# A change to a kernel

A Trainium2 kernel in raw Bass. Each change is traced through the code before it is run; then its result is given, and at the end why.

## The inputs

From the reference program:

~~~python
kernel_name = 'mk_dlrm_tower_d1_rec_r8_83f2f5'
~~~

The reference program's inputs, by name, type and shape:

~~~text
dense_ctx: float32 [1024, 16]
ids: int32 [1024, 39]
tbl_0: float32 [1000, 16]
tbl_1: float32 [12500, 16]
tbl_2: float32 [1250, 16]
tbl_3: float32 [125000, 16]
tbl_4: float32 [12500, 16]
tbl_5: float32 [1250, 16]
tbl_6: float32 [1250, 16]
tbl_7: float32 [125000, 16]
tbl_8: float32 [1000, 16]
tbl_9: float32 [1000, 16]
tbl_10: float32 [12500, 16]
tbl_11: float32 [1000, 16]
tbl_12: float32 [1250, 16]
tbl_13: float32 [1000, 16]
tbl_14: float32 [125000, 16]
tbl_15: float32 [1250, 16]
tbl_16: float32 [125000, 16]
tbl_17: float32 [125000, 16]
tbl_18: float32 [1250, 16]
tbl_19: float32 [125000, 16]
tbl_20: float32 [1250, 16]
tbl_21: float32 [1250, 16]
tbl_22: float32 [1250, 16]
tbl_23: float32 [12500, 16]
tbl_24: float32 [125000, 16]
tbl_25: float32 [125000, 16]
tbl_26: float32 [1250, 16]
tbl_27: float32 [1250, 16]
tbl_28: float32 [12500, 16]
tbl_29: float32 [12500, 16]
tbl_30: float32 [1000, 16]
tbl_31: float32 [125000, 16]
tbl_32: float32 [12500, 16]
tbl_33: float32 [1000, 16]
tbl_34: float32 [1250, 16]
tbl_35: float32 [12500, 16]
tbl_36: float32 [1250, 16]
tbl_37: float32 [1250, 16]
tbl_38: float32 [125000, 16]
W_top1: float32 [272, 512]
b_top1: float32 [512]
W_top2: float32 [512, 256]
b_top2: float32 [256]
W_top3: float32 [256, 1]
L0_rec_W0: float32 [1521, 128]
L0_rec_W1: float32 [2496, 128]
L0_rec_W2: float32 [2496, 128]
L0_rec_b0: float32 [128]
L0_rec_b1: float32 [128]
L0_rec_b2: float32 [128]
~~~

## The kernel

This version passes the check below. Lines that stand in the diff are not repeated here, as marked.

~~~python
from contextlib import ExitStack
import concourse.bass as bass
from concourse import mybir
F32 = mybir.dt.float32
F32R = mybir.dt.float32r
I32 = mybir.dt.int32
U32 = mybir.dt.uint32
ALU = mybir.AluOpType
ACT = mybir.ActivationFunctionType
P = 128
B, F, D = 1024, 39, 16
L, H = 128, 64
DENSE = 16
# ... lines 14 to 21 stand in the diff
P0 = SPT * F
T0 = -(-SHIFTS // SPT)
# ... lines 24 to 58 stand in the diff
    first_jobs, chunk_jobs, PER = plan()
    n1, n0 = len(layer_jobs(1)), len(layer_jobs(0))
    jobs1, jobs0, jobs2 = chunk_jobs[:n1], chunk_jobs[n1:n1 + n0], chunk_jobs[n1 + n0:]
    x_dram = nc.dram_tensor("x_rows", (XROWS, COLS), F32, kind="Internal").ap()
    with ExitStack() as ctx:
        def sb(name, shape, dt=F32):
            return ctx.enter_context(nc.sbuf_tensor(name, shape, dt))
        def pb(name):
            return ctx.enter_context(nc.psum_tensor(name, [P, CH], F32))
        def sem(name):
            return ctx.enter_context(nc.semaphore(name))
        ids_all = sb("ids_all", [P, BLOCKS * F], I32)
        ids_now = sb("ids_now", [P, F], I32)
        emb = sb("emb", [P, F * D])
        x_t = sb("x_t", [F, D * P])
        ident = sb("ident", [P, P])
# ... lines 75 to 120 stand in the diff
        ident_made = sem("ident_made")
        ids_copied = sem("ids_copied")
        emb_in = sem("emb_in")
        t_made = sem("t_made")
        t_copied = sem("t_copied")
# ... lines 126 to 137 stand in the diff
        r01_used = sem("r01_used")
        r2_made = sem("r2_made")
        r2_used = sem("r2_used")
        folded = sem("folded")
        top_in = sem("top_in")
        ps_m_made = sem("ps_m_made")
        ps_m_read = sem("ps_m_read")
# ... lines 145 to 160 stand in the diff
        def blocks(eng, body):
            with eng.Fori(0, BLOCKS - 1) as i:
                body(i, False)
            body(BLOCKS - 1, True)
        def x_cols(row0, dims, c):
            return bass.AP(x_dram.tensor, c * CH + row0 * COLS,
                           [[s * COLS, n] for s, n in dims] + [[1, CH]])
        block = ctx.enter_context(nc.Block())
        @block.sync
# ... lines 170 to 183 stand in the diff
            def store_x(i):
                wait_apart(sp, t_copied, QS * (i + 1))
                cols = bass.AP(x_dram.tensor, i * (D * P), [[COLS, F], [1, D * P]])
                again = bass.AP(x_dram.tensor, i * (D * P) + F * COLS, [[COLS, XROWS - F], [1, D * P]])
                sp.dma_start(cols, x_t[:]).then_inc(x_stored, 16)
                sp.dma_start(again, x_t[0:XROWS - F, :]).then_inc(x_stored, 16)
            def load_shift(c):
                for j in range(SPT):
                    rows = slice(j * F, (j + 1) * F)
                    sp.dma_start(x_self[rows], x_cols(0, [[1, F]], c)).then_inc(x_self_in, 16)
                    sp.dma_start(x_shift[rows], x_cols(j, [[1, F], [SPT, T0]], c)).then_inc(x_self_in, 16)
            def load_pair(g, c):
                t = g * GT
                for odd in range(2):
                    sp.dma_start(x_pair[odd * H:(odd + 1) * H, t:t + GT, :],
                                 x_cols(2 * t + odd, [[0, H], [2, GT]], c)).then_inc(x_pair_in[g], 16)
# ... lines 200 to 205 stand in the diff
                wait_made(sp, j, None)
            def body(i, last):
                for q in range(QS):
                    c = i * QS + q
                    end = last and q == QS - 1
                    if q == QS - 1 and not last:
                        wait_apart(sp, x_stored, 32 * (i + 2))
                    if not end:
                        load_shift(c + 1)
                    if q == 2 and not last:
                        store_x(i + 1)
                    if not end:
                        for g, j in enumerate(jobs2):
                            wait_made(sp, j, c)
                            if g == 0:
                                for j0 in jobs0:
                                    wait_made(sp, j0, c)
                            load_pair(g, c + 1)
            blocks(sp, body)
            wait_made(sp, jobs2[-1], CHUNKS - 1)
            wait_made(sp, jobs2[-2], CHUNKS - 1)
            for k in range(2):
                sp.dma_start(wt1[:, k, :], w_top1[k * P:(k + 1) * P, :]).then_inc(top_in, 16)
            sp.dma_start(wt1[0:DENSE, 2, :], w_top1[2 * P:, :]).then_inc(top_in, 16)
            sp.dma_start(wt2, w_top2.rearrange("(k p) n -> p k n", p=P)).then_inc(top_in, 16)
            sp.dma_start(wt3, w_top3).then_inc(top_in, 16)
            sp.dma_start(bt1, b_top1).then_inc(top_in, 16)
            sp.dma_start(bt2, b_top2).then_inc(top_in, 16)
            sp.wait_ge(ps_m_read, 2 * (M1 + M2) // P + 2)
            sp.dma_start(out.rearrange("b o -> o b"), y_sb).then_inc(out_stored, 16)
            sp.wait_ge(out_stored, 16)
        @block.gpsimd
        def _(pool):
            nc.gpsimd.memset(ident[:], 0.0).then_inc(ident_zero, 1)
            pool.wait_ge(ident_zero, 1)
            nc.gpsimd.affine_select(out=ident[:], in_=ident[:], compare_op=ALU.not_equal, fill=1.0, base=0,
                                    pattern=[[-1, P]], channel_multiplier=1).then_inc(ident_made, 1)
            pool.sem_inc(r01_used, 1)
            pool.sem_inc(r2_used, 1)
            pool.wait_ge(ids_in, 16)
            def next_ids(i):
                if not (type(i) is int and i == 0):
# ... lines 248 to 320 stand in the diff
                nc.scalar.activation(h[H:P, :], ps[layer][0:H, :], ACT.Relu,
                                     bias=bias[layer][0:H, :]).then_inc(h_made[layer], 1)
            def relu_direct0(c):
                act.wait_ge(r01_used, c + 1)
                nc.scalar.activation(r01[0:H, :], ps[0][H:P, :], ACT.Relu,
                                     bias=bias[0][H:P, :]).then_inc(ps_free[0], 1)
            def relu2(c):
                wait_used(act, jobs2[-1], c)
                act.wait_ge(r2_used, c + 1)
                nc.scalar.activation(r2[:], ps[2][:], ACT.Relu, bias=bias[2][:]).then_inc(r2_made, 1)
# ... lines 331 to 340 stand in the diff
                    end = last and q == QS - 1
# ... lines 342 to 374 stand in the diff
                                     ACT.Copy).then_inc(ps_m_read, 1)
# ... lines 376 to 445 stand in the diff
                rows = emb[:].rearrange("p (f d) -> p d f", d=D)
                for k in range(QS):
# ... lines 448 to 506 stand in the diff
            for half_b in range(2):
# ... lines 508 to 514 stand in the diff
            for half_b in range(2):
                pe.wait_ge(ps_m_read, max(n - 1, 2 * M1 // P + (half_b + 1) * (M2 // P)))
                for k in range(M2 // P):
                    mm = nc.tensor.matmul(ps_m[n % 2][0:1, :], wt3[:, k:k + 1], hid2[half_b][:, k, :],
                                          start=k == 0, stop=k == M2 // P - 1)
                mm.then_inc(ps_m_made, 1)
                n += 1
def pair_rows():
    import numpy as np
    a = np.full((T0, SPT, F), -1)
    b = np.full((T0, SPT, F), -1)
    for t in range(T0):
        for j in range(SPT):
            s = t * SPT + j
            if s < SHIFTS:
                for f in range(F):
                    g = (f + s) % F
                    a[t, j, f] = f * F + g
                    if s:
                        b[t, j, f] = g * F + f
    return a, b
def kernel(**inputs):
    import numpy as np
    import concourse.bacc as bacc
    from concourse.bass_utils import run_bass_kernel_spmd
    nc = bacc.Bacc("TRN2", target_bir_lowering=False, num_devices=1)
    arrays = {}
    def give(name, a):
        a = np.ascontiguousarray(a)
        arrays[name] = a
        return nc.dram_tensor(name, a.shape, mybir.dt.from_np(a.dtype), kind="ExternalInput").ap()
    w0 = np.asarray(inputs["L0_rec_W0"])
    w0 = np.concatenate([w0, np.zeros((1, L), w0.dtype)])
    pairs = [w0[rows].transpose(1, 2, 0, 3).reshape(P0, T0, L) for rows in pair_rows()]
    args = [
        give("ids", np.asarray(inputs["ids"])),
        [give(f"tbl_{f}", np.asarray(inputs[f"tbl_{f}"])) for f in range(F)],
        give("dense_t", np.asarray(inputs["dense_ctx"]).T),
        give("w_top1", np.asarray(inputs["W_top1"])),
        give("b_top1", np.asarray(inputs["b_top1"]).reshape(M1 // P, P).T),
        give("w_top2", np.asarray(inputs["W_top2"])),
        give("b_top2", np.asarray(inputs["b_top2"]).reshape(M2 // P, P).T),
        give("w_top3", np.asarray(inputs["W_top3"]).reshape(M2 // P, P).T),
        give("w0a", pairs[0]),
        give("w0b", pairs[1]),
        give("w1", np.asarray(inputs["L0_rec_W1"])),
        give("w2", np.asarray(inputs["L0_rec_W2"])),
        give("b0", np.asarray(inputs["L0_rec_b0"])),
        give("b1", np.asarray(inputs["L0_rec_b1"])),
        give("b2", np.asarray(inputs["L0_rec_b2"])),
    ]
    out = nc.dram_tensor("y", (B, 1), F32, kind="ExternalOutput").ap()
    cin_tower(nc, *args, out)
    r = run_bass_kernel_spmd(nc, [arrays], core_ids=[0])
    return r.results[0]["y"]
~~~

## The check

Each version is built for the chip and then run in the instruction-level simulator with its race detector on. The run must end, and the outputs must be finite and agree with the reference within bounds. A version can fail by a data race, a semaphore race, a deadlock, NaN or inf, wrong values, a read of memory that it has not written, or a refusal by the build. The simulator fills memory that was never written with NaN and refuses most reads of bytes that still belong to an earlier tile. The race detector takes semaphore waits and drains, with what follows from them, as order. Queue order serves between TensorE's matmuls and transposes, except in the row-tile case below; on another engine it does not order a compute instruction's write after an earlier compute instruction's read, whatever the distance. It also counts as data races, when nothing orders them, two engines on one PSUM bank and 32-partition quadrant, reads included; two matmuls from different row tiles of one tiling mode into one bank and quadrant; and two Pool instructions in which different Q7 cores both read or both write the same 16 partitions, the cores being counted from each operand's start partition. A wait on an engine's compute instruction covers its earlier compute instructions. Most reads of SBUF or PSUM bytes last written under another tensor's name are refused, padding included.

## Change 1, to the kernel above

~~~diff
--- before.py
+++ after.py
@@ -14,8 +14,9 @@
 COLS = B * D
 BLOCKS = B // P
 CH = 512
-DPC = CH // P
-QS = D // DPC
+QS = 4
+BC = P // QS
+DPT = CH // P
 CHUNKS = BLOCKS * QS
 SHIFTS = (F + 1) // 2
 SPT = P // F
@@ -24,35 +25,38 @@
 T1 = -(-F // 2)
 XROWS = 2 * T0 * SPT + F
 XROWS = F + SPT * T0
-GT = 4
+GT = 2
 M1, M2 = 512, 256
+NAT, DVE_LO, POOL_LO = range(3)
+H_PSUM = False
+LAG = 1
+EARLY = 1
+RING = (4, 2, 2)
 class Job:
-    def __init__(self, layer, t0, n, split):
-        self.layer, self.t0, self.n, self.split = layer, t0, n, split
+    def __init__(self, layer, t0, n, kind):
+        self.layer, self.t0, self.n, self.kind = layer, t0, n, kind
+        self.split = kind != NAT
         self.parts = P0 if layer == 0 else P
-SPLIT = {(1, 1), (1, 3), (2, 1), (2, 3)}
+KINDS = {0: "NDNN", 1: "NDNPNDNPDN", 2: "NDNPNDNPDN"}
 def layer_jobs(layer):
     tiles = T0 if layer == 0 else T1
-    return [Job(layer, t, min(GT, tiles - t), (layer, t // GT) in SPLIT) for t in range(0, tiles, GT)]
-NATIVE_RING, SPLIT_RING = 2, 2
-EARLY = 1
+    return [Job(layer, t, min(GT, tiles - t), "NDP".index(KINDS[layer][t // GT])) for t in range(0, tiles, GT)]
 def plan():
     first, chunk = layer_jobs(0), layer_jobs(1) + layer_jobs(0) + layer_jobs(2)
-    start = {}
-    for kind in (False, True):
-        start[kind] = 0
+    per = []
+    for kind in (NAT, DVE_LO, POOL_LO):
+        n = 0
         for j in first:
-            if j.split == kind:
-                j.n_before = start[kind]
-                start[kind] += 1
-    per = {}
-    for kind in (False, True):
-        per[kind] = 0
+            if j.kind == kind:
+                j.n_before = n
+                n += 1
+        start = n
         for j in chunk:
-            if j.split == kind:
-                j.n_before = start[kind] + per[kind]
-                per[kind] += 1
-    assert per[False] % NATIVE_RING == 0 and per[True] % SPLIT_RING == 0
+            if j.kind == kind:
+                j.n_before = n
+                n += 1
+        per.append(n - start)
+        assert per[kind] * QS % RING[kind] == 0
     return first, chunk, per
 def cin_tower(nc, ids, tables, dense_t, w_top1, b_top1, w_top2, b_top2, w_top3,
               w0a, w0b, w1, w2, b0, b1, b2, out):
@@ -75,46 +79,52 @@
         x_self = sb("x_self", [P0, CH])
         x_shift = sb("x_shift", [P0, T0, CH])
         x_pair = sb("x_pair", [P, T1, CH])
-        h1 = sb("h1", [P, CH])
-        h2 = sb("h2", [P, CH])
-        z_nat = [sb(f"z_nat{i}", [P, GT, CH]) for i in range(NATIVE_RING)]
-        z_raw = [sb(f"z_raw{i}", [P, GT, CH]) for i in range(SPLIT_RING)]
-        z_hi = [sb(f"z_hi{i}", [P, GT, CH], F32R) for i in range(SPLIT_RING)]
-        z_lo = [sb(f"z_lo{i}", [P, GT, CH], F32R) for i in range(SPLIT_RING)]
+        kinds = (NAT, DVE_LO, POOL_LO)
+        z = [[sb(f"z{k}_{i}", [P, GT, CH]) for i in range(RING[k])] for k in kinds]
+        z_hi, z_lo = ([[sb(f"z{k}_{part}{i}", [P, GT, CH], F32R) for i in range(RING[k] if k else 0)]
+                       for k in kinds] for part in ("hi", "lo"))
         r01 = sb("r01", [P, CH])
         r2 = sb("r2", [P, CH])
-        acc01 = sb("acc01", [P, CH])
-        acc2 = sb("acc2", [P, CH])
-        half = sb("half", [P, 2, CH // 2])
+        fold = sb("fold", [P, CH])
         sum01 = sb("sum01", [P, B])
         sum2 = sb("sum2", [P, B])
         dense = sb("dense", [DENSE, B])
         bias = [sb(f"bias{i}", [P, 1]) for i in range(3)]
-        w0_sb = sb("w0_sb", [P0, T0, L])
-        w_sb = [w0_sb, sb("w1_sb", [P, T1, L]), sb("w2_sb", [P, T1, L])]
-        slot = {}
-        for j in layer_jobs(0) + layer_jobs(1) + layer_jobs(2):
+        all_jobs = layer_jobs(0) + layer_jobs(1) + layer_jobs(2)
+        w_at, s_at, n_nat, n_split = {}, {}, 0, 0
+        for j in all_jobs:
             if j.split:
-                for t in range(j.t0, j.t0 + j.n):
-                    slot[j.layer, t] = len(slot)
-        w_hi = sb("w_hi", [P, len(slot), L], F32R)
-        w_lo = sb("w_lo", [P, len(slot), L], F32R)
+                s_at[j.layer, j.t0] = n_split
+                n_split += j.n
+            else:
+                w_at[j.layer, j.t0] = n_nat
+                n_nat += j.n
+        w_nat = sb("w_nat", [P, n_nat, L])
+        w_hi = sb("w_hi", [P, n_split, L], F32R)
+        w_lo = sb("w_lo", [P, n_split, L], F32R)
+        stage = x_pair[:].rearrange("p t (a l) -> p (t a) l", l=L)
+        w0_a, w0_b = stage[0:P0, 0:T0, :], stage[0:P0, T0:2 * T0, :]
+        w_raw = stage[:, 2 * T0:2 * T0 + n_split, :]
+        def w_dst(j):
+            return w_raw[:, s_at[j.layer, j.t0]:][:, 0:j.n, :] if j.split else w_nat[:, w_at[j.layer, j.t0]:][:, 0:j.n, :]
         wt1 = x_pair[:, 0:3, :]
         wt2 = x_pair[:, 3:5, :].rearrange("p a (k n) -> p (a k) n", n=M2)
         wt3 = x_pair[:, 5, 0:M2 // P]
         bt1 = x_pair[:, 6, 0:M1 // P]
         bt2 = x_pair[:, 6, 8:8 + M2 // P]
-        hid1 = [z_nat[0], z_nat[1]]
-        hid2 = [z_raw[0], z_raw[1]]
+        hid1 = [z[NAT][0:2], z[NAT][2:4]]
+        hid2 = z[DVE_LO]
         y_sb = x_pair[0:1, 7:9, :].rearrange("p a n -> p (a n)")
+        h1, h2 = (pb("h1"), pb("h2")) if H_PSUM else (sb("h1", [P, CH]), sb("h2", [P, CH]))
         ps = [pb("ps_layer0"), pb("ps_layer1"), pb("ps_layer2")]
         ps_t = [pb("ps_t0"), pb("ps_t1")]
-        ps_m = [pb("ps_m0"), pb("ps_m1")]
+        ps_m = ps_t
         ids_in = sem("ids_in")
         small_in = sem("small_in")
         w0_in = sem("w0_in")
         w_in = sem("w_in")
         w0_made = sem("w0_made")
+        pads_zero = sem("pads_zero")
         w_hi_made = sem("w_hi_made")
         w_split_made = sem("w_split_made")
         ident_zero = sem("ident_zero")
@@ -126,12 +136,10 @@
         x_stored = sem("x_stored")
         x_self_in = sem("x_self_in")
         x_pair_in = [sem(f"x_pair_in{g}") for g in range(n1)]
-        nat_made = sem("nat_made")
-        nat_used = sem("nat_used")
-        raw_made = sem("raw_made")
-        hi_made = sem("hi_made")
-        lo_made = sem("lo_made")
-        pair_used = sem("pair_used")
+        z_made = [sem(f"z_made{k}") for k in kinds]
+        hi_made = [sem(f"hi_made{k}") for k in kinds]
+        lo_made = [sem(f"lo_made{k}") for k in kinds]
+        z_used = [sem(f"z_used{k}") for k in kinds]
         h_made = [sem("h1_made"), sem("h2_made")]
         ps0_free = sem("ps0_free")
         r01_made = sem("r01_made")
@@ -145,16 +153,18 @@
         out_stored = sem("out_stored")
         ps_free = [ps0_free, r01_made, r2_made]
         passed = {nc.sync: sem("sp_passed"), nc.gpsimd: sem("pool_passed"), nc.tensor: sem("pe_passed")}
+        W_DMAS = 2 * (n1 + 1)
         def place(job, c):
             absent = job.layer == 2 and type(c) is int and c == CHUNKS - 1
-            return job.n_before - absent * sum(j.split == job.split for j in jobs0)
+            return job.n_before - absent * sum(j.kind == job.kind for j in jobs0)
         def count(job, c):
-            return place(job, c) + 1 if c is None else c * PER[job.split] + place(job, c) + 1
+            return place(job, c) + 1 if c is None else c * PER[job.kind] + place(job, c) + 1
+        def ring(job, c, q):
+            return (place(job, c) + (0 if c is None else q * PER[job.kind])) % RING[job.kind]
         def wait_made(eng, job, c):
-            wait_apart(eng, raw_made if job.split else nat_made, count(job, c))
+            wait_apart(eng, z_made[job.kind], count(job, c))
         def wait_used(eng, job, c):
-            ring = SPLIT_RING if job.split else NATIVE_RING
-            eng.wait_ge(pair_used if job.split else nat_used, count(job, c) + ring)
+            eng.wait_ge(z_used[job.kind], count(job, c) + RING[job.kind])
         def wait_apart(eng, s, value):
             eng.wait_ge(s, value)
             eng.sem_inc(passed[eng], 1)
@@ -170,14 +180,14 @@
         def _(sp):
             sp.dma_start(ids_all[:].rearrange("p (a f) -> p a f", f=F),
                          ids.rearrange("(a p) f -> p a f", p=P)).then_inc(ids_in, 16)
-            sp.dma_start(w0_sb[:], w0a).then_inc(w0_in, 16)
-            sp.dma_start(z_raw[0][0:P0].rearrange("p a n -> p (a n)")[:, 0:T0 * L],
-                         w0b.rearrange("p t l -> p (t l)")).then_inc(w0_in, 16)
-            for w, dst in ((w1, w_sb[1]), (w2, w_sb[2])):
-                full = F // 2
-                sp.dma_start(dst[:, 0:full, :],
-                             w[0:full * P, :].rearrange("(t p) l -> p t l", p=P)).then_inc(w_in, 16)
-                sp.dma_start(dst[0:H, full, :], w[full * P:F * H, :]).then_inc(w_in, 16)
+            sp.dma_start(w0_a, w0a).then_inc(w0_in, 16)
+            sp.dma_start(w0_b, w0b).then_inc(w0_in, 16)
+            for w, jobs in ((w1, layer_jobs(1)), (w2, layer_jobs(2))):
+                for j in jobs:
+                    full = min(j.n, F // 2 - j.t0)
+                    sp.dma_start(w_dst(j)[:, 0:full, :], w[j.t0 * P:(j.t0 + full) * P, :].rearrange(
+                        "(t p) l -> p t l", p=P)).then_inc(w_in, 16)
+                sp.dma_start(w_dst(j)[0:H, full, :], w[(T1 - 1) * P:F * H, :]).then_inc(w_in, 16)
             for i, b in enumerate((b0, b1, b2)):
                 sp.dma_start(bias[i][:], b.rearrange("(p o) -> p o", o=1)).then_inc(small_in, 16)
             sp.dma_start(dense[:], dense_t).then_inc(small_in, 16)
@@ -200,6 +210,7 @@
             store_x(0)
             sp.wait_ge(x_stored, 32)
             load_shift(0)
+            sp.wait_ge(w_split_made, 1)
             for g in range(n1):
                 load_pair(g, 0)
             for j in first_jobs:
@@ -248,73 +259,88 @@
                     wait_apart(pool, emb_in, 16 * F * i)
                 nc.gpsimd.tensor_copy(ids_now[:], ids_all[:, bass.ds(i * F, F)]).then_inc(ids_copied, 1)
                 wait_apart(pool, ids_copied, i + 1)
-            def gather(f0, f1):
-                for f in range(f0, f1):
+            def gather(fields):
+                for f in fields:
                     nc.gpsimd.indirect_dma_start(
                         out=emb[:, f * D:(f + 1) * D], out_offset=None, in_=tables[f],
                         in_offset=bass.IndirectOffsetOnAxis(ap=ids_now[:, f:f + 1].bitcast(U32), axis=0),
                     ).then_inc(emb_in, 16)
             next_ids(0)
-            gather(0, F)
+            gather(range(F))
             pool.wait_ge(t_made, QS)
             next_ids(1)
-            gather(0, F // 2)
-            def add(acc, r, q, made, used, c):
+            gather(range(F // 2))
+            def sum_dims(which, total, r, made, used, c):
                 wait_apart(pool, made, c + 2)
-                if q == 0:
-                    nc.gpsimd.tensor_copy(acc[:], r[:]).then_inc(used, 1)
-                else:
-                    nc.gpsimd.tensor_tensor(acc[:], acc[:], r[:], ALU.add).then_inc(used, 1)
+                n, level = CH // 2, 0
+                nc.gpsimd.tensor_tensor(fold[:, 0:n], r[:, 0:n], r[:, n:2 * n], ALU.add).then_inc(used, 1)
                 wait_apart(pool, used, c + 2)
-            def body(i, last):
+                at = 0
+                while n > 2 * BC:
+                    n //= 2
+                    nc.gpsimd.tensor_tensor(fold[:, at + 2 * n:at + 3 * n], fold[:, at:at + n],
+                                            fold[:, at + n:at + 2 * n], ALU.add).then_inc(folded, 1)
+                    at, level = at + 2 * n, level + 1
+                    wait_apart(pool, folded, c * 6 + which * 3 + level)
+                nc.gpsimd.tensor_tensor(total[:, bass.ds(c * BC, BC)], fold[:, at:at + BC],
+                                        fold[:, at + BC:at + 2 * BC], ALU.add).then_inc(folded, 1)
+                wait_apart(pool, folded, c * 6 + which * 3 + 3)
+            def lo(j, c, q):
+                k = ring(j, c, q)
+                pool.wait_ge(hi_made[POOL_LO], count(j, c))
+                nc.gpsimd.tensor_tensor(z_lo[POOL_LO][k][0:j.parts, 0:j.n, :], z[POOL_LO][k][0:j.parts, 0:j.n, :],
+                                        z_hi[POOL_LO][k][0:j.parts, 0:j.n, :].bitcast(F32),
+                                        ALU.subtract).then_inc(lo_made[POOL_LO], 1)
+            share = [range(F * n // QS, F * (n + 1) // QS) for n in (2, 3, 0, 1)]
+            def body(i, last, last_gather):
                 for q in range(QS):
                     c = i * QS + q
-                    add(acc01, r01, q, r01_made, r01_used, c)
-                    if not last:
-                        if q == 0:
-                            gather(F // 2, F)
-                        if q == 2:
-                            wait_apart(pool, t_made, QS * (i + 2))
-                    add(acc2, r2, q, r2_made, r2_used, c)
-                for n, (acc, total) in enumerate(((acc01, sum01), (acc2, sum2))):
-                    nc.gpsimd.tensor_tensor(half[:, n, :], acc[:, 0:CH // 2], acc[:, CH // 2:CH],
-                                            ALU.add).then_inc(folded, 1)
-                pool.wait_ge(folded, 4 * i + 2)
-                for n, (acc, total) in enumerate(((acc01, sum01), (acc2, sum2))):
-                    nc.gpsimd.tensor_tensor(total[:, bass.ds(i * P, P)], half[:, n, 0:P], half[:, n, P:2 * P],
-                                            ALU.add).then_inc(folded, 1)
+                    end = last and q == QS - 1
+                    gathers = [] if last_gather and (q >= 2 or last) else list(share[q])
+                    if q == 2 and gathers:
+                        wait_apart(pool, t_made, QS * (i + 2))
+                        next_ids(i + 2)
+                    los = [j for j in chunk_jobs if j.kind == POOL_LO and not (end and j.layer == 0)]
+                    each = -(-len(gathers) // max(1, len(los) - 1))
+                    for n, j in enumerate(los):
+                        if j.layer == 2 and (n == 0 or los[n - 1].layer != 2):
+                            sum_dims(0, sum01, r01, r01_made, r01_used, c)
+                        lo(j, c, q)
+                        gather(gathers[:each])
+                        gathers = gathers[each:]
+                    gather(gathers)
+                    if not los:
+                        sum_dims(0, sum01, r01, r01_made, r01_used, c)
+                    sum_dims(1, sum2, r2, r2_made, r2_used, c)
             with pool.Fori(0, BLOCKS - 2) as i:
-                body(i, False)
-                next_ids(i + 2)
-                gather(0, F // 2)
-            body(BLOCKS - 2, False)
-            body(BLOCKS - 1, True)
+                body(i, False, False)
+            body(BLOCKS - 2, False, True)
+            body(BLOCKS - 1, True, True)
         @block.scalar
         def _(act):
             for free in ps_free:
                 act.sem_inc(free, 1)
             act.wait_ge(w0_made, 2)
-            act.wait_ge(w_in, 64)
-            for (layer, t), s in slot.items():
-                rows = P0 if layer == 0 else P
-                last_w = nc.scalar.activation(w_hi[0:rows, s, :], w_sb[layer][0:rows, t, :], ACT.Copy)
-            last_w.then_inc(w_hi_made, 1)
+            act.wait_ge(w_in, W_DMAS * 16)
+            nc.scalar.activation(w_hi[:], w_raw, ACT.Copy).then_inc(w_hi_made, 1)
             act.wait_ge(small_in, 64)
             def copy_x(i):
                 if type(i) is not int:
                     act.wait_ge(x_stored, 32 * i)
                 for k in range(QS):
                     act.wait_ge(t_made, QS * i + k + 1)
-                    nc.scalar.activation(x_t[:, k * CH:(k + 1) * CH], ps_t[k % 2][0:F, :],
+                    rows = x_t[:].rearrange("f (q d b) -> f d q b", q=QS, d=D)
+                    nc.scalar.activation(rows[:, k * DPT:(k + 1) * DPT],
+                                         ps_t[k % 2][0:F, :].rearrange("f (d q b) -> f d q b", q=QS, b=BC),
                                          ACT.Copy).then_inc(t_copied, 1)
-            def split_hi(job, c):
+            def split_hi(job, c, q):
                 if job.split:
-                    n = count(job, c)
-                    act.wait_ge(raw_made, n)
-                    act.wait_ge(pair_used, n)
-                    k = place(job, c) % SPLIT_RING
-                    nc.scalar.activation(z_hi[k][0:job.parts, 0:job.n, :], z_raw[k][0:job.parts, 0:job.n, :],
-                                         ACT.Copy).then_inc(hi_made, 1)
+                    n, kind = count(job, c), job.kind
+                    act.wait_ge(z_made[kind], n)
+                    act.wait_ge(z_used[kind], n)
+                    k = ring(job, c, q)
+                    nc.scalar.activation(z_hi[kind][k][0:job.parts, 0:job.n, :], z[kind][k][0:job.parts, 0:job.n, :],
+                                         ACT.Copy).then_inc(hi_made[kind], 1)
             def relu_h(layer, h, last_job, c):
                 wait_used(act, last_job, c)
                 nc.scalar.activation(h[0:H, :], ps[layer][0:H, :], ACT.Relu, bias=bias[layer][0:H, :])
@@ -331,10 +357,10 @@
             early = [j for j in jobs1 if j.split][:EARLY]
             copy_x(0)
             for j in first_jobs:
-                split_hi(j, None)
+                split_hi(j, None, 0)
             relu_h(0, h1, first_jobs[-1], None)
             for j in early:
-                split_hi(j, 0)
+                split_hi(j, 0, 0)
             def body(i, last):
                 for q in range(QS):
                     c = i * QS + q
@@ -342,33 +368,38 @@
                     relu_direct0(c)
                     for j in jobs1:
                         if j not in early:
-                            split_hi(j, c)
+                            split_hi(j, c, q)
                     if not end:
                         for j in jobs0:
-                            split_hi(j, c)
+                            split_hi(j, c, q)
                     relu_h(1, h2, jobs1[-1], c)
                     nc.scalar.activation(r01[H:P, :], ps[1][H:P, :], ACT.Relu,
                                          bias=bias[1][H:P, :]).then_inc(r01_made, 1)
                     for g, j in enumerate(jobs2):
-                        split_hi(j, c)
-                        if g == 2 and not end:
+                        split_hi(j, c, q)
+                        if g == len(jobs2) // 2 and not end:
                             relu_h(0, h1, jobs0[-1], c)
                     if not end:
                         for j in early:
-                            split_hi(j, c + 1)
+                            split_hi(j, c + 1, q + 1)
                     relu2(c)
                     if q == 1 and not last:
                         copy_x(i + 1)
             blocks(act, body)
             act.wait_ge(top_in, 7 * 16)
             n = 0
-            for hid, b, ms in ((hid1, bt1, M1 // P), (hid2, bt2, M2 // P)):
-                for half_b in range(2):
-                    for m in range(ms):
-                        act.wait_ge(ps_m_made, n + 1)
-                        nc.scalar.activation(hid[half_b][:, m, :], ps_m[n % 2][:], ACT.Relu,
-                                             bias=b[:, m:m + 1]).then_inc(ps_m_read, 1)
-                        n += 1
+            for half_b in range(2):
+                for m in range(M1 // P):
+                    act.wait_ge(ps_m_made, n + 1)
+                    nc.scalar.activation(hid1[half_b][m // 2][:, m % 2, :], ps_m[n % 2][:], ACT.Relu,
+                                         bias=bt1[:, m:m + 1]).then_inc(ps_m_read, 1)
+                    n += 1
+            for half_b in range(2):
+                for m in range(M2 // P):
+                    act.wait_ge(ps_m_made, n + 1)
+                    nc.scalar.activation(hid2[half_b][:, m, :], ps_m[n % 2][:], ACT.Relu,
+                                         bias=bt2[:, m:m + 1]).then_inc(ps_m_read, 1)
+                    n += 1
             for half_b in range(2):
                 act.wait_ge(ps_m_made, n + 1)
                 nc.scalar.activation(y_sb[:, half_b * CH:(half_b + 1) * CH], ps_m[n % 2][0:1, :],
@@ -376,70 +407,70 @@
                 n += 1
         @block.vector
         def _(dve):
-            dve.sem_inc(lo_made, SPLIT_RING)
-            nc.vector.memset(w_sb[1][H:P, T1 - 1, :], 0.0)
-            nc.vector.memset(w_sb[2][H:P, T1 - 1, :], 0.0).then_inc(w0_made, 1)
+            dve.sem_inc(lo_made[DVE_LO], RING[DVE_LO])
+            dve.sem_inc(lo_made[POOL_LO], RING[POOL_LO])
+            nc.vector.memset(w_dst(jobs1[-1])[H:P, jobs1[-1].n - 1, :], 0.0)
+            pads = nc.vector.memset(w_dst(jobs2[-1])[H:P, jobs2[-1].n - 1, :], 0.0)
+            for j in first_jobs:
+                if j.split:
+                    pads = nc.vector.memset(w_dst(j)[96:P], 0.0)
+            pads.then_inc(pads_zero, 1)
+            dve.wait_ge(pads_zero, 1)
             dve.wait_ge(w0_in, 32)
-            nc.vector.tensor_tensor(w0_sb[:].rearrange("p t l -> p (t l)"), w0_sb[:].rearrange("p t l -> p (t l)"),
-                                    z_raw[0][0:P0].rearrange("p a n -> p (a n)")[:, 0:T0 * L],
-                                    ALU.add).then_inc(w0_made, 1)
+            for j in first_jobs:
+                w0_sum = nc.vector.tensor_tensor(w_dst(j)[0:P0], w0_a[:, j.t0:j.t0 + j.n, :],
+                                                 w0_b[:, j.t0:j.t0 + j.n, :], ALU.add)
+            w0_sum.then_inc(w0_made, 2)
             dve.wait_ge(w_hi_made, 1)
-            for (layer, t), s in slot.items():
-                rows = P0 if layer == 0 else P
-                last_w = nc.vector.tensor_tensor(w_lo[0:rows, s, :], w_sb[layer][0:rows, t, :],
-                                                 w_hi[0:rows, s, :].bitcast(F32), ALU.subtract)
-            last_w.then_inc(w_split_made, 1)
-            def product(job, c, x, h):
-                n = count(job, c)
-                k = place(job, c)
+            nc.vector.tensor_tensor(w_lo[:], w_raw, w_hi[:].bitcast(F32), ALU.subtract).then_inc(w_split_made, 1)
+            def product(job, c, q, x, h):
+                n, k = count(job, c), ring(job, c, q)
                 if job.split:
-                    dst, made = z_raw[k % SPLIT_RING], raw_made
-                    dve.wait_ge(lo_made, n)
+                    dve.wait_ge(lo_made[job.kind], n)
                 else:
-                    dst, made = z_nat[k % NATIVE_RING], nat_made
-                    dve.wait_ge(nat_used, n)
+                    dve.wait_ge(z_used[NAT], n)
                 rows = job.parts
-                nc.vector.tensor_tensor(dst[0:rows, 0:job.n, :], x,
+                nc.vector.tensor_tensor(z[job.kind][k][0:rows, 0:job.n, :], x,
                                         h.rearrange("p (o n) -> p o n", o=1).broadcast_to([rows, job.n, CH]),
-                                        ALU.mult).then_inc(made, 1)
-            def split_lo(job, c):
-                dve.wait_ge(hi_made, count(job, c))
-                k = place(job, c) % SPLIT_RING
-                rows = job.parts
-                nc.vector.tensor_tensor(z_lo[k][0:rows, 0:job.n, :], z_raw[k][0:rows, 0:job.n, :],
-                                        z_hi[k][0:rows, 0:job.n, :].bitcast(F32),
-                                        ALU.subtract).then_inc(lo_made, 1)
-            def layer(jobs, c, chunk_of_x, h, wait_x):
-                pending = None
+                                        ALU.mult).then_inc(z_made[job.kind], 1)
+            def split_lo(job, c, q):
+                dve.wait_ge(hi_made[DVE_LO], count(job, c))
+                k, rows = ring(job, c, q), job.parts
+                nc.vector.tensor_tensor(z_lo[DVE_LO][k][0:rows, 0:job.n, :], z[DVE_LO][k][0:rows, 0:job.n, :],
+                                        z_hi[DVE_LO][k][0:rows, 0:job.n, :].bitcast(F32),
+                                        ALU.subtract).then_inc(lo_made[DVE_LO], 1)
+            def layer(jobs, c, q, h, wait_x):
+                pending = []
                 for g, j in enumerate(jobs):
                     wait_x(g)
                     x = x_shift[:, j.t0:j.t0 + j.n, :] if j.layer == 0 else x_pair[:, j.t0:j.t0 + j.n, :]
-                    product(j, c, x, h)
-                    if pending is not None:
-                        split_lo(pending, c)
-                    pending = j if j.split else None
-                if pending is not None:
-                    split_lo(pending, c)
-            def layer0(jobs, c, chunk):
+                    product(j, c, q, x, h)
+                    if j.kind == DVE_LO:
+                        pending.append((g, j))
+                    if pending and pending[0][0] <= g - LAG:
+                        split_lo(pending.pop(0)[1], c, q)
+                for _, j in pending:
+                    split_lo(j, c, q)
+            def layer0(jobs, c, q, chunk):
                 def wait_x(g):
                     if g == 0:
                         dve.wait_ge(x_self_in, 2 * SPT * 16 * (chunk + 1))
-                layer(jobs, c, chunk, x_self[:], wait_x)
-            layer0(first_jobs, None, 0)
+                layer(jobs, c, q, x_self[:], wait_x)
+            layer0(first_jobs, None, 0, 0)
             def body(i, last):
                 for q in range(QS):
                     c = i * QS + q
                     dve.wait_ge(h_made[0], c + 1)
-                    layer(jobs1, c, c, h1[:], lambda g: dve.wait_ge(x_pair_in[g], 32 * (c + 1)))
+                    layer(jobs1, c, q, h1[:], lambda g: dve.wait_ge(x_pair_in[g], 32 * (c + 1)))
                     if not (last and q == QS - 1):
-                        layer0(jobs0, c, c + 1)
+                        layer0(jobs0, c, q, c + 1)
                     dve.wait_ge(h_made[1], c + 1)
-                    layer(jobs2, c, c, h2[:], lambda g: None)
+                    layer(jobs2, c, q, h2[:], lambda g: None)
             blocks(dve, body)
         @block.tensor
         def _(pe):
-            pe.sem_inc(nat_used, NATIVE_RING)
-            pe.sem_inc(pair_used, SPLIT_RING)
+            for k in kinds:
+                pe.sem_inc(z_used[k], RING[k])
             pe.wait_ge(ident_made, 1)
             def transposes(i):
                 wait_apart(pe, emb_in, 16 * F * (i + 1))
@@ -448,59 +479,53 @@
                     n = QS * i + k
                     if not (type(n) is int and n < 2):
                         wait_apart(pe, t_copied, n - 1)
-                    for d in range(DPC):
+                    for d in range(DPT):
                         last_t = nc.tensor.transpose(ps_t[k % 2][0:F, d * P:(d + 1) * P],
-                                                     rows[:, k * DPC + d, :], ident[:])
+                                                     rows[:, k * DPT + d, :], ident[:])
                     last_t.then_inc(t_made, 1)
-            def contract(jobs, c, bank, free):
+            def contract(jobs, c, q, bank, free):
                 pe.wait_ge(ps_free[bank], free)
                 for j in jobs:
-                    rows = j.parts
-                    n = count(j, c)
-                    first, last = j is jobs[0], j is jobs[-1]
+                    n, k, rows = count(j, c), ring(j, c, q), j.parts
                     if j.split:
-                        pe.wait_ge(lo_made, n + SPLIT_RING)
-                        k = place(j, c) % SPLIT_RING
-                        for t in range(j.n):
-                            s = slot[j.layer, j.t0 + t]
-                            for p, (w, z) in enumerate(((w_hi, z_hi), (w_lo, z_hi), (w_hi, z_lo))):
-                                mm = nc.tensor.matmul(ps[bank][:], w[0:rows, s, :], z[k][0:rows, t, :],
-                                                      start=first and t == 0 and p == 0,
-                                                      stop=last and t == j.n - 1 and p == 2)
-                        mm.then_inc(pair_used, 1)
+                        pe.wait_ge(lo_made[j.kind], n + RING[j.kind])
+                        s = s_at[j.layer, j.t0]
+                        passes = ((w_hi, s, z_hi), (w_lo, s, z_hi), (w_hi, s, z_lo))
                     else:
-                        pe.wait_ge(nat_made, n)
-                        k = place(j, c) % NATIVE_RING
-                        for t in range(j.n):
-                            mm = nc.tensor.matmul(ps[bank][:], w_sb[j.layer][0:rows, j.t0 + t, :],
-                                                  z_nat[k][0:rows, t, :],
-                                                  start=first and t == 0, stop=last and t == j.n - 1)
-                        mm.then_inc(nat_used, 1)
+                        pe.wait_ge(z_made[NAT], n)
+                        passes = ((w_nat, w_at[j.layer, j.t0], z),)
+                    for t in range(j.n):
+                        for p, (w, at, zs) in enumerate(passes):
+                            mm = nc.tensor.matmul(
+                                ps[bank][:], w[0:rows, at + t, :], zs[j.kind][k][0:rows, t, :],
+                                start=j is jobs[0] and t == 0 and p == 0,
+                                stop=j is jobs[-1] and t == j.n - 1 and p == len(passes) - 1)
+                    mm.then_inc(z_used[j.kind], 1)
             transposes(0)
             pe.wait_ge(w0_made, 2)
             pe.wait_ge(w_split_made, 1)
-            contract(first_jobs, None, 0, 1)
-            pe.wait_ge(w_in, 64)
+            contract(first_jobs, None, 0, 0, 1)
+            pe.wait_ge(w_in, W_DMAS * 16)
             def body(i, last):
                 for q in range(QS):
                     c = i * QS + q
-                    contract(jobs1, c, 1, c + 1)
+                    contract(jobs1, c, q, 1, c + 1)
                     if not (last and q == QS - 1):
-                        contract(jobs0, c, 0, c + 2)
-                    contract(jobs2, c, 2, c + 1)
+                        contract(jobs0, c, q, 0, c + 2)
+                    contract(jobs2, c, q, 2, c + 1)
                     if q == 1 and not last:
                         transposes(i + 1)
             blocks(pe, body)
             pe.wait_ge(top_in, 7 * 16)
-            pe.wait_ge(folded, 4 * BLOCKS)
+            pe.wait_ge(folded, 6 * CHUNKS)
             n = 0
             for half_b in range(2):
                 cols = slice(half_b * CH, (half_b + 1) * CH)
                 for m in range(M1 // P):
                     if n >= 2:
                         pe.wait_ge(ps_m_read, n - 1)
-                    for k, (w, z) in enumerate(((wt1[:, 0], sum01), (wt1[:, 1], sum2), (wt1[0:DENSE, 2], dense))):
-                        mm = nc.tensor.matmul(ps_m[n % 2][:], w[:, m * P:(m + 1) * P], z[:, cols],
+                    for k, (w, maps) in enumerate(((wt1[:, 0], sum01), (wt1[:, 1], sum2), (wt1[0:DENSE, 2], dense))):
+                        mm = nc.tensor.matmul(ps_m[n % 2][:], w[:, m * P:(m + 1) * P], maps[:, cols],
                                               start=k == 0, stop=k == 2)
                     mm.then_inc(ps_m_made, 1)
                     n += 1
@@ -508,7 +533,7 @@
                 for m in range(M2 // P):
                     pe.wait_ge(ps_m_read, max(n - 1, (half_b + 1) * (M1 // P)))
                     for k in range(M1 // P):
-                        mm = nc.tensor.matmul(ps_m[n % 2][:], wt2[:, k, m * P:(m + 1) * P], hid1[half_b][:, k, :],
+                        mm = nc.tensor.matmul(ps_m[n % 2][:], wt2[:, k, m * P:(m + 1) * P], hid1[half_b][k // 2][:, k % 2, :],
                                               start=k == 0, stop=k == M1 // P - 1)
                     mm.then_inc(ps_m_made, 1)
                     n += 1
~~~

### Trace

**Step 1. Hunks in order.**
- Constants: QS=4, BC=32, DPT=4. GT goes from 4 to 2. `RING=(4,2,2)`. Job kinds are N, D and P.
- `plan`: per-kind places and totals.
- Buffers: `z`, `z_hi`, `z_lo` per kind. `acc01`, `acc2`, `half` are replaced by `fold`. `w_nat` is new, and `w_raw`, `w0_a`, `w0_b` are staged in `x_pair`. `hid1`/`hid2` lie over `z`, and `ps_m = ps_t`.
- Semaphores: `z_made`, `hi_made`, `lo_made`, `z_used` per kind; `pads_zero`; ten `x_pair_in`.
- SP: weight loads per job, and a `w_split_made` wait before `load_pair`.
- Pool: `sum_dims`, `lo`, spread gathers.
- ACT: one `w_hi` copy, a reordered `copy_x`, `split_hi` with `ring`, new head indices.
- DVE: pads, `w0` sum, one `w_lo`, products with LAG.
- PE: `contract` with `passes`, `folded` target 6*CHUNKS.

**Step 2. Plan arithmetic.** F=39, SPT=3, T0=7, T1=20, P0=117. Layer 0 has 4 jobs of 2,2,2,1 tiles ("NDNN"). Layers 1 and 2 have 10 jobs each. "NDNPNDNPDN" holds N=5, D=3, P=2. Totals per chunk are N 5+3+5=13, D 3+1+3=7, P 4. The asserts see 52%4, 28%2 and 16%2, all 0. `ring` adds q*PER only; the dropped i*QS*PER is 52i, 28i or 16i, a multiple of the ring. Early jobs use q+1, which may be 4; that adds another multiple. On chunk 31, layer 2 subtracts 3 N and 1 D through `absent`, matching the skipped jobs0. Slots agree on all engines.

**Step 3. Space.** Bytes per partition: ids 1404, emb 2496, x_t 8192, ident 512, x_self 2048, x_shift 14336, x_pair 40960, h 4096, z N 16384, D 24576, P 24576, r 4096, fold 2048, sums 8192, dense 4096, w_nat 25*512=12800, w_hi and w_lo 22*512*2=22528. The sum is about 193340, against about 208 KiB usable by the Trainium skill's SBUF page. It fits by well over 5 KiB. PSUM uses five banks.

**Step 4. Weight staging.** Are all bytes of `w_raw` written before `nc.scalar.activation(w_hi[:], w_raw, ...)`? The stage has 80 slots: w0_a 0..6, w0_b 7..13, w_raw 14..35. Split jobs of layers 1 and 2 have t0 at most 16, so `full` is 2 and all 128 rows arrive. The layer 0 D job gets rows 0..116 from the sum, and rows 96..127 from the memset. The memset and sum overlap at 96..116, and `dve.wait_ge(pads_zero, 1)` orders them. Job 9 (t0=18) has full=1, then `[0:H, 1]` from row 2432; its upper half is memset in `w_nat`. Each layer issues 10+1 DMAs, so W_DMAS=22 is right. ACT waits `w0_made` 2 (`then_inc(w0_made, 2)`, one increment) and `w_in` 352.

**Step 5. Reuse of x_pair.** Could `load_pair(g, 0)` overwrite weights still being read? The added `sp.wait_ge(w_split_made, 1)` follows DVE's `w_lo`, which itself follows ACT's `w_hi` and DVE's sums. Everything stays under the name `x_pair`. No cycle appears: `w_split_made` needs only startup DMAs, DVE and ACT.

**Step 6. Column order.** Does the new layout match the sums? `rows` views x_t as (q d b) with 4,16,32; pass k writes d=4k..4k+3, reading PSUM as (d q b). Thus a chunk is 16 dims by 32 batch columns. `sum_dims` writes fold[0:256], then n=128 writes [256:384], n=64 writes [384:448], and the total adds [384:416] and [416:448] into `total[:, c*32:+32]`, which is i*128+q*32. `folded` rises 3 per call, 6 per chunk; waits c*6+which*3+1, +2, +3 match, and the final 192 equals 6*32. Every step on `fold` is separated by a wait, and the final wait protects the next call.

**Step 7. Ring hazards.** Product n of a split kind waits `lo_made >= n` with RING=2 seeded, so lo n-2 is done, hence hi n-2 too; PE does not read raw z for split kinds. `split_hi` waits `z_used >= n`, so PE finished slot n-2, which covers both `z_hi` and `z_lo` before they are rewritten. PE waits `n + RING`. N products wait `z_used[NAT] >= n` with 4 seeded. These close.

**Step 8. A semaphore with two incrementers.** `lo_made[POOL_LO]` is seeded by DVE but raised by Pool. Could a Pool increment arrive before the seed? Pool's first `lo` waits `hi_made[POOL_LO]`, which follows ACT's wait on `z_made`, raised by a DVE product after `dve.sem_inc`. The order is causal.

**Step 9. Deadlock, middle chunk.** DVE's product 6 of a layer needs N four back, the previous layer's job 9, so PE must have passed that layer's P job 7. Pool serves layer 1's P jobs, then `sum_dims(0)` (r01_made, which needs only layer 1 and layer 0 work), then layer 2's P jobs. `sum_dims(1,c)` needs relu2(c), after ACT's early split for c+1; that needs DVE product 1 of c+1 and PE's layer 2 job 5, neither needing later Pool work. `h1` for c+1 is made after ACT's sixth jobs2 entry, and waits PE's layer 0 of c. DVE job 8's lo comes after product 9, which needs N job 0 used. No cycle.

**Step 10. Gathers.** Shares are 19..28, 29..38, 0..8, 9..18. Block i+1 is complete at q=1, before PE transposes. At q=2 Pool waits `t_made` QS*(i+2) before overwriting emb. `each` is ceil(10/3)=4 for the shares of ten fields and ceil(9/3)=3 for 0..8, so all are issued by the third lo. The loop ends at i=5, loading the first half of block 7; body(6) issues the other half in q=0,1. The total matches 16*F per block.

**Step 11. h, r01, x buffers.** `relu_h(0, h1)` rewrites h1 after ACT has waited on a jobs2 `z_made`, which covers DVE's layer 1 reads. h2 is rewritten after jobs1 waits of the next chunk. `load_pair` waits each jobs2 product, and `load_shift(c+1)` follows the earlier jobs0 waits. Ten groups of two tiles cover T1=20 exactly.

**Step 12. Head and shared banks.** ps_m is ps_t: the last `copy_x` precedes later ACT relu2, Pool's folds and PE's `folded` wait. hid1 writes z[NAT] after `ps_m_made`, which covers earlier PE reads. hid2 over z[D] was read by ACT itself; the chain hi_made, lo_made, PE, ps_m_made orders that write after the read. Indices m//2, m%2 agree on ACT and PE.

**Step 13. Pool operands.** `lo` works SBUF to SBUF on 128 rows from partition 0, as do the folds, so each Q7 core stays on its own 16 partitions. A fp32r output from Pool is the least certain operand; the Trainium skill does not say it is refused.

**Step 14. Weighing.** No fault was found. The riskiest new access is Pool's write of `z_lo[POOL_LO]`, closed by `pool.wait_ge(hi_made[POOL_LO], count(j, c))` behind ACT's `z_used` wait. The forecast is a pass, with residual doubt over fp32r on Pool and unseen builder checks.

Verdict before the run: it passes the check (chance of passing: 77 in 100).

### Result

The version passed the check.

## Why change 1 passed

A near version failed with a data race:

~~~text
RaceCondition: Single-core race (core 0)
WRITE(x_pair) without proper synchronization with prior op WRITE(x_pair) which is DVE instruction #3, but this WRITE is only synchronized with DVE instructions through #0.
Prior Instruction I-2584 : DVE Memset out=[dt.float32@x_pair_set+984832:[[10240, 32], [1, 256]]] mode=Const constant=0 
Current Instruction I-2587 : DVE TensorTensor out=[dt.float32@x_pair_set+1792:[[10240, 117], [1, 256]]] in=[dt.float32@x_pair_set+256:[[10240, 117], [1, 256]], dt.float32@x_pair_set+1152:[[10240, 117], [1, 256]]] op=AluOpType.add 
~~~

From that version to this one:

~~~diff
--- before.py
+++ after.py
@@ -125,4 +125,5 @@
         w_in = sem("w_in")
         w0_made = sem("w0_made")
+        pads_zero = sem("pads_zero")
         w_hi_made = sem("w_hi_made")
         w_split_made = sem("w_split_made")
@@ -410,8 +411,10 @@
             dve.sem_inc(lo_made[POOL_LO], RING[POOL_LO])
             nc.vector.memset(w_dst(jobs1[-1])[H:P, jobs1[-1].n - 1, :], 0.0)
-            nc.vector.memset(w_dst(jobs2[-1])[H:P, jobs2[-1].n - 1, :], 0.0)
+            pads = nc.vector.memset(w_dst(jobs2[-1])[H:P, jobs2[-1].n - 1, :], 0.0)
             for j in first_jobs:
                 if j.split:
-                    nc.vector.memset(w_dst(j)[96:P], 0.0)
+                    pads = nc.vector.memset(w_dst(j)[96:P], 0.0)
+            pads.then_inc(pads_zero, 1)
+            dve.wait_ge(pads_zero, 1)
             dve.wait_ge(w0_in, 32)
             for j in first_jobs:
~~~

The easiest place to break is the layer 0 weight slot staged in `x_pair`. `w_dst(j)[96:P]` is zeroed on rows 96 to 127, then the DVE sum writes `w_dst(j)[0:P0]`, rows 0 to 116, so both write rows 96 to 116 of the same slots. The order is held by `pads.then_inc(pads_zero, 1)` and `dve.wait_ge(pads_zero, 1)`, placed before the first sum. A reversed completion would leave zeros where weights belong.

The near version lacks exactly those lines, and the message names the pair. The memset writes at 984832 = 96*10240 + 1792, over 32 partitions and 256 elements. The add writes at 1792 = 14*128, over 117 partitions and the same 256 elements. Its inputs at 256 and 1152 start at tile 2 of `w0_a` and of `w0_b`, so this is the layer 0 D job. The deciding rule comes from the message: DVE instruction #3 is not ordered before a later DVE write by queue position alone. The Trainium skill's VectorE page gives the related measured case, that back-to-back DVE instructions do not make a read after a write safe. It does not measure two overlapping writes. `pads` ends as the D job's memset, the overlapping one. What the near version would do on a chip is not run.

The trace in hindsight. Step 4 decided it: it found the overlap "at 96..116" and closed it with the `pads_zero` wait, the same pair as in the near version's message. One step is false in part. Step 9 says product 6 of a layer needs "the previous layer's job 9". That holds for layer 1 from chunk 1 on. For layer 2 before chunk 31, and for layer 1 in chunk 0, the N product four back is layer 0's job 3; layer 0 has only four jobs. In chunk 31, which skips `jobs0`, layer 2's is layer 1's job 9. No cycle follows from the right values either. For layer 2, PE gets there only past layer 1's P jobs, and Pool serves those before it waits for anything of layer 2 in that chunk; for layer 1 in chunk 0, no P job comes before it. The pass settles, for the build and simulator, step 13's doubt about a Pool write of `F32R` and the deadlock question; it settles nothing about a chip. The verdict rested on printed lines.

To carry over. When weights are zero-padded by a memset whose rows overlap a later write by the same Vector engine, check for a wait that covers the memset, or an explicit drain, before that write. Queue position did not serve as order here.
